# A change to a kernel

A Trainium2 kernel in Tile for eight cores. Each change is traced through the code before it is run; then its result is given, and at the end why.

## The inputs

From the reference program:

~~~python
kernel_name = 'mk_adj_ffn_d1_adj_r2_f63699'
~~~

The reference program's inputs, by name, type and shape, before any split over the cores:

~~~text
x: bfloat16 [16, 512, 128]
adj: bfloat16 [16, 512, 512]
L0_gnn_Wq: bfloat16 [128, 128]
L0_gnn_Wk: bfloat16 [128, 128]
L0_gnn_Wv: bfloat16 [128, 128]
L0_gnn_Wo: bfloat16 [128, 128]
L0_gnn_bo: bfloat16 [128]
L0_ffn_router_w: bfloat16 [8, 128]
L0_ffn_w1: bfloat16 [8, 341, 128]
L0_ffn_w2: bfloat16 [8, 128, 341]
L0_ffn_w3: bfloat16 [8, 341, 128]
~~~

## The kernel

This version passes the check below. Lines that stand in the diff are not repeated here, as marked.

~~~python
from concourse import mybir
from concourse.libnrt import PhysicalAddress, get_dma_mask_from_physical, logical_to_physical_core_id
from concourse.masks import make_identity
BF = mybir.dt.bfloat16
F32 = mybir.dt.float32
U32 = mybir.dt.uint32
ALU = mybir.AluOpType
ACT = mybir.ActivationFunctionType
AX = mybir.AxisListType
SH = ("core_a", "core_b", "hbm")
GROUPS = [list(range(8))]
H = 341
# ... lines 13 to 18 stand in the diff
        "x": (SH, None, None),
        "adj": (SH, None, None),
        "L0_ffn_w1": (SH, None, None),
        "L0_ffn_w2": (SH, None, None),
        "L0_ffn_w3": (SH, None, None),
    }
def kernel(tc, ins, outs):
# ... lines 26 to 36 stand in the diff
        rw = cp.tile([8, 128], BF, name="rw")
        bo_b = cp.tile([128, 128], BF, name="bo_b")
        adj_sb = cp.tile([128, 2, 4, 512], BF, name="adj_sb")
# ... lines 40 to 51 stand in the diff
            w = ins["L0_ffn_" + n]
            SP.dma_start(out=w13[:, i, 0:2], in_=w[0, 0:256].rearrange("(k p) c -> p k c", p=128))
            SP.dma_start(out=w13[0:85, i, 2], in_=w[0, 256:341])
        SP.dma_start(out=w2n[:], in_=ins["L0_ffn_w2"][0])
        SP.dma_start(out=wn[:, 3], in_=ins["L0_gnn_Wo"][:, :])
        SP.dma_start(out=rw[:], in_=ins["L0_ffn_router_w"][:, :])
# ... lines 58 to 118 stand in the diff
            for g in range(2):
                PE.transpose(
                    pw4[:, g * 128 : g * 128 + 128], wo_pad[:, g].rearrange("p h d -> p (h d)"), ident[:]
                )
# ... lines 123 to 129 stand in the diff
            for t in range(4):
# ... lines 131 to 227 stand in the diff
                    pd[:, t * 4 : t * 4 + 4], ob[:, t * 128 : t * 128 + 128], sel4[:], start=(t == 0), stop=(t == 3)
                )
            rf = wp.tile([128, 16], F32, name="rf", tag="rf")
            rd = wp.tile([128, 16, 32], BF, name="rd", tag="rd")
            V.reciprocal(rf[:], pd[:, 0:16])
            V.tensor_copy(rd[:], rf[:].rearrange("p (a o) -> p a o", o=1).to_broadcast([128, 16, 32]))
            for t in range(4):
                PE.matmul(
                    pd[:, 512 + t * 128 : 512 + t * 128 + 128],
                    rd[:, t * 4 : t * 4 + 4].rearrange("p h j -> p (h j)"),
                    ident[:],
                    start=(t == 0),
                    stop=(t == 3),
                )
# ... lines 242 to 248 stand in the diff
                for g in range(2):
                    PE.matmul(
                        p[:, t * 128 : t * 128 + 128],
                        oT[b, g][:, t * 128 : t * 128 + 128],
                        woT[:, g],
                        start=(n == 0),
# ... lines 255 to 303 stand in the diff
            V.tensor_tensor(
                gates[:, b], m1[:], z2[:].rearrange("p (t o) -> p t o", o=1).to_broadcast([128, 4, 8]), ALU.mult
# ... lines 306 to 312 stand in the diff
            SP.dma_start(
                out=gb[:, b],
# ... lines 315 to 360 stand in the diff
                    cc.wait_entry_barrier(synchronizes=[every[:, b, 1:8]])
                    inc = 0
                    for r in range(1, 8):
                        ph = logical_to_physical_core_id(arm.logical + r, arm.node_id_4, trn_type="TRN2")
                        inc += bin(get_dma_mask_from_physical(ph, root)).count("1")
                    cc.wait_inc(recv, inc, acquire=[every[:, b, 1:8]])
            SP.dma_start(
# ... lines 368 to 391 stand in the diff
~~~

## The check

Each version is built for the chip and then run in the instruction-level simulator with its race detector on. The run must end, and the outputs must be finite and agree with the reference within bounds. A version can fail by a data race, a semaphore race, a deadlock, NaN or inf, wrong values, a read of memory that it has not written, or a refusal by the build. The simulator fills memory that was never written with NaN and refuses most reads of bytes that still belong to an earlier tile. Tile gives a tile its slot at its first write; tiles of one tag take their slots in the order in which the code first writes them, while other ready work may be reordered; a deadlock over slots is found when the kernel is built. The race detector takes semaphore waits and drains, with what follows from them, as order. Queue order serves between TensorE's matmuls and transposes, except in the row-tile case below; on another engine it does not order a compute instruction's write after an earlier compute instruction's read, whatever the distance. It also counts as data races, when nothing orders them, two engines on one PSUM bank and 32-partition quadrant, reads included; two matmuls from different row tiles of one tiling mode into one bank and quadrant; and two Pool instructions in which different Q7 cores both read or both write the same 16 partitions, the cores being counted from each operand's start partition. A wait on an engine's compute instruction covers its earlier compute instructions. Most reads of SBUF or PSUM bytes last written under another tensor's name are refused, padding included.

## Change 1, to the kernel above

~~~diff
--- before.py
+++ after.py
@@ -13,6 +13,8 @@
 KT = [(0, 128), (128, 128), (256, 85)]
 W3O = 342
 W2O = 684
+SIG = 2.0**-59
+LSIG = 40.8956838
 WC = 1068
 def input_shard_spec():
     return {
@@ -26,11 +28,13 @@
     nc = tc.nc
     x, adj, out = ins["x"], ins["adj"], outs[0]
     V, S, G, PE, SP = nc.vector, nc.scalar, nc.gpsimd, nc.tensor, nc.sync
+    ET = mybir.EngineType
     with (
         tc.sbuf_pool(name="const", bufs=1) as cp,
         tc.sbuf_pool(name="work", bufs=3) as wp,
         tc.psum_pool(name="ps", bufs=3) as ps,
         tc.psum_pool(name="acc", bufs=2) as pa,
+        tc.manual_schedule(engines={ET.PE, ET.Activation, ET.DVE, ET.Pool}),
     ):
         x_sb = cp.tile([128, 2, 4, 128], BF, name="x_sb")
         wn = cp.tile([128, 4, 128], BF, name="wn")
@@ -40,12 +44,43 @@
         w13 = cp.tile([128, 2, 3, 128], BF, name="w13")
         w2n = cp.tile([128, H], BF, name="w2n")
         warm = cp.tile([128, 1], F32, name="warm")
+        ident = cp.tile([128, 128], BF, name="ident")
+        identf = cp.tile([128, 128], F32, name="identf")
+        mhalf = cp.tile([128, 4], F32, name="mhalf")
+        eps6 = cp.tile([128, 1], F32, name="eps6")
+        epsl = cp.tile([128, 1], F32, name="epsl")
+        sel4 = cp.tile([128, 4], BF, name="sel4")
+        krow = cp.tile([128, 1], F32, name="krow")
+        iota8i = cp.tile([128, 8], mybir.dt.int32, name="iota8i")
+        iota8 = cp.tile([128, 8], F32, name="iota8")
+        wqT = cp.tile([128, 2, 4, 32], BF, name="wqT")
+        wkT = cp.tile([128, 2, 4, 32], BF, name="wkT")
+        wvT = cp.tile([128, 128], BF, name="wvT")
+        wo_pad = cp.tile([128, 2, 4, 32], BF, name="wo_pad")
+        woT = cp.tile([128, 2, 128], BF, name="woT")
+        rwT = cp.tile([128, 8], F32, name="rwT")
+        wown = cp.tile([128, WC], BF, name="wown")
+        wall = cp.tile([128, 8, WC], BF, name="wall")
+        qT = cp.tile([128, 2, 2, 512], BF, name="qT")
+        kT = cp.tile([128, 2, 2, 512], BF, name="kT")
+        vp = cp.tile([128, 2, 4, 8, 32], BF, name="vp")
+        adjT = cp.tile([128, 2, 4, 512], BF, name="adjT")
+        nmT = cp.tile([128, 2, 512], BF, name="nmT")
+        x2 = cp.tile([128, 2, 4, 128], F32, name="x2")
+        xb = cp.tile([128, 2, 4, 128], F32, name="xb")
+        xn2T = cp.tile([128, 2, 512], BF, name="xn2T")
+        gd = nc.dram_tensor("gd", [2, 8, 4, 128], BF)
+        gb = cp.tile([128, 2, 4096], BF, name="gb")
+        gates = cp.tile([128, 2, 4, 8], BF, name="gates")
+        ys = cp.tile([128, 2, 512], BF, name="ys")
+        every = cp.tile([128, 2, 8, 512], BF, name="every")
         V.memset(warm[:], 0.0)
+        S.dma_start(out=wn[:, 0], in_=ins["L0_gnn_Wq"][:, :])
+        SP.dma_start(out=x_sb[:, 0], in_=x[0].rearrange("(p t) c -> p t c", t=4))
+        S.dma_start(out=wn[:, 1], in_=ins["L0_gnn_Wk"][:, :])
+        SP.dma_start(out=adj_sb[:, 0], in_=adj[0].rearrange("(p t) k -> p t k", t=4))
         S.activation(warm[:], warm[:], ACT.Exp)
-        SP.dma_start(out=x_sb[:, 0], in_=x[0].rearrange("(p t) c -> p t c", t=4))
-        for i, n in enumerate(["Wq", "Wk", "Wv"]):
-            S.dma_start(out=wn[:, i], in_=ins["L0_gnn_" + n][:, :])
-        SP.dma_start(out=adj_sb[:, 0], in_=adj[0].rearrange("(p t) k -> p t k", t=4))
+        SP.dma_start(out=wn[:, 2], in_=ins["L0_gnn_Wv"][:, :])
         SP.dma_start(out=x_sb[:, 1], in_=x[1].rearrange("(p t) c -> p t c", t=4))
         SP.dma_start(out=adj_sb[:, 1], in_=adj[1].rearrange("(p t) k -> p t k", t=4))
         for i, n in enumerate(["w1", "w3"]):
@@ -58,61 +93,57 @@
         SP.dma_start(
             out=bo_b[:], in_=ins["L0_gnn_bo"][:].rearrange("(o c) -> o c", o=1).to_broadcast([128, 128])
         )
-        ident = cp.tile([128, 128], BF, name="ident")
         make_identity(nc, ident[:])
-        identf = cp.tile([128, 128], F32, name="identf")
+        G.memset(mhalf[:], -0.5)
+        G.memset(eps6[:], 1e-6)
+        G.memset(epsl[:], 1e-6 * SIG)
+        V.memset(wqT[:], 0.0)
+        V.memset(wkT[:], 0.0)
+        V.memset(vp[:, 0], 0.0)
+        V.memset(vp[:, 0, :, :, 16:17], 1.0)
+        V.memset(nmT[:], 0.0)
+        i32 = ident[:].rearrange("p (h j) -> p h j", j=32)[:, :, 16]
         V.tensor_copy(identf[:], ident[:])
-        mhalf = cp.tile([128, 4], F32, name="mhalf")
-        G.memset(mhalf[:], -0.5)
-        eps6 = cp.tile([128, 1], F32, name="eps6")
-        G.memset(eps6[:], 1e-6)
-        sel4 = cp.tile([128, 4], BF, name="sel4")
-        V.tensor_copy(sel4[:], ident[:].rearrange("p (h j) -> p h j", j=32)[:, :, 16])
-        krow = cp.tile([128, 1], F32, name="krow")
-        V.tensor_reduce(krow[:], ident[:].rearrange("p (h j) -> p h j", j=32)[:, :, 16], AX.X, ALU.add)
-        iota8i = cp.tile([128, 8], mybir.dt.int32, name="iota8i")
-        G.iota(iota8i[:], pattern=[[1, 8]], base=0, channel_multiplier=0)
-        iota8 = cp.tile([128, 8], F32, name="iota8")
-        G.tensor_copy(iota8[:], iota8i[:])
+        V.tensor_copy(sel4[:], i32)
+        V.tensor_reduce(krow[:], i32, AX.X, ALU.add)
+        def late_consts():
+            G.memset(vp[:, 1], 0.0)
+            G.memset(vp[:, 1, :, :, 16:17], 1.0)
+            G.memset(wo_pad[:], 0.0)
+            G.memset(wown[:, 683:684], 0.0)
+            G.memset(wown[:, W2O + 256 : W2O + 384], 0.0)
+            G.iota(iota8i[:], pattern=[[1, 8]], base=0, channel_multiplier=0)
+            G.tensor_copy(iota8[:], iota8i[:])
         def psb(dt=F32, name="big"):
             n = 1024 if dt == F32 else 2048
             return ps.tile([128, n], dt, name=name, tag="big")
-        wqT = cp.tile([128, 2, 4, 32], BF, name="wqT")
-        wkT = cp.tile([128, 2, 4, 32], BF, name="wkT")
-        wvT = cp.tile([128, 128], BF, name="wvT")
-        G.memset(wqT[:], 0.0)
-        G.memset(wkT[:], 0.0)
-        pw = psb(BF, "pw")
-        for i in range(3):
-            PE.transpose(pw[:, i * 128 : i * 128 + 128], wn[:, i], ident[:])
-        V.tensor_scalar(
-            wqT[:, :, :, 0:16], pw[:, 0:128].rearrange("p (g h d) -> p g h d", g=2, d=16), 0.25, None, ALU.mult
-        )
-        V.tensor_copy(wkT[:, :, :, 0:16], pw[:, 128:256].rearrange("p (g h d) -> p g h d", g=2, d=16))
-        V.tensor_copy(wvT[:], pw[:, 256:384])
-        wo_pad = cp.tile([128, 2, 4, 32], BF, name="wo_pad")
-        woT = cp.tile([128, 2, 128], BF, name="woT")
-        rwT = cp.tile([128, 8], F32, name="rwT")
-        G.memset(wo_pad[:], 0.0)
-        wown = cp.tile([128, WC], BF, name="wown")
-        wall = cp.tile([128, 8, WC], BF, name="wall")
-        G.memset(wown[:], 0.0)
-        def prep_ffn():
+        def prep_qkv():
+            pw = psb(BF, "pw")
+            for i in range(2):
+                PE.transpose(pw[:, i * 128 : i * 128 + 128], wn[:, i], ident[:])
+            S.activation(
+                wqT[:, :, :, 0:16], pw[:, 0:128].rearrange("p (g h d) -> p g h d", g=2, d=16), ACT.Copy, scale=0.25
+            )
+            S.copy(wkT[:, :, :, 0:16], pw[:, 128:256].rearrange("p (g h d) -> p g h d", g=2, d=16))
+        def prep_v():
+            pw = psb(BF, "pwv")
+            PE.transpose(pw[:, 0:128], wn[:, 2], ident[:])
+            S.copy(wvT[:], pw[:, 0:128])
+        def prep_w13():
             pw2 = psb(BF, "pw2")
             for i in range(2):
                 for k, (o, n) in enumerate(KT):
                     PE.transpose(pw2[:, i * 342 + o : i * 342 + o + n], w13[0:n, i, k], ident[0:n, 0:n])
-            V.tensor_copy(wown[:, 0:341], pw2[:, 0:341])
-            V.tensor_copy(wown[:, 342:683], pw2[:, 342:683])
+            V.tensor_copy(
+                wown[:, 0:684].rearrange("p (a n) -> p a n", a=2)[:, :, 0:341],
+                pw2[:, 0:684].rearrange("p (a n) -> p a n", a=2)[:, :, 0:341],
+            )
+        def prep_w2():
             pw3 = psb(BF, "pw3")
             for k, (o, n) in enumerate(KT):
                 PE.transpose(pw3[0:n, k * 128 : k * 128 + 128], w2n[:, o : o + n], ident[:])
             V.tensor_copy(wown[:, W2O : W2O + 256], pw3[:, 0:256])
             V.tensor_copy(wown[0:85, W2O + 256 : W2O + 384], pw3[0:85, 256:384])
-            with tc.collective(replica_groups=GROUPS, shared_outs=[wall[:]], sems=1) as cc:
-                (recv,) = cc.sems
-                inc = cc.remote_dma_broadcast_einops(wall[:], wown[:], remote_sem=recv, repeat="R p f -> S p R f")
-                cc.wait_inc(recv, inc, acquire=[wall[:]])
         def prep_wo():
             V.tensor_copy(wo_pad[:, :, :, 0:16], wn[:, 3].rearrange("p (g h d) -> p g h d", g=2, d=16))
             pw4 = psb(BF, "pw4")
@@ -123,7 +154,7 @@
             PE.transpose(pw4[:, 256:264], rw[:], ident[0:8, 0:8])
             V.tensor_copy(woT[:], pw4[:, 0:256].rearrange("p (g c) -> p g c", g=2))
             V.tensor_copy(rwT[:], pw4[:, 256:264])
-        def layernorm(src, xn, tag):
+        def ln_stats(src, tag):
             st = wp.tile([128, 4, 6], F32, name="st" + tag, tag="st")
             mv = wp.tile([128, 4, 2], F32, name="mv" + tag, tag="mv")
             rs = wp.tile([128, 4], F32, name="rs" + tag, tag="rs")
@@ -131,97 +162,210 @@
                 V.bn_stats(st[:, t], src[:, t])
             for t in range(4):
                 V.bn_aggr(mv[:, t], st[:, t])
+            return mv, rs
+        def ln_rstd(mv, rs):
             G.tensor_scalar(rs[:], mv[:, :, 1], 1e-5, None, ALU.add)
             G.tensor_tensor(rs[:], rs[:], mhalf[:], ALU.pow)
+        def ln_apply(src, xn, mv, rs):
             for t in range(4):
                 V.tensor_scalar(xn[:, t], src[:, t], mv[:, t, 0:1], rs[:, t : t + 1], ALU.subtract, ALU.mult)
-        qT = cp.tile([128, 2, 2, 512], BF, name="qT")
-        kT = cp.tile([128, 2, 2, 512], BF, name="kT")
-        vp = cp.tile([128, 2, 4, 8, 32], BF, name="vp")
-        G.memset(vp[:], 0.0)
-        G.memset(vp[:, :, :, :, 16:17], 1.0)
-        adjT = cp.tile([128, 2, 4, 512], BF, name="adjT")
-        x2 = cp.tile([128, 2, 4, 128], F32, name="x2")
-        xn2T = cp.tile([128, 2, 512], BF, name="xn2T")
-        gd = nc.dram_tensor("gd", [2, 8, 4, 128], BF)
-        gb = cp.tile([128, 2, 4096], BF, name="gb")
-        gates = cp.tile([128, 2, 4, 8], BF, name="gates")
-        def qkv(b):
-            xnT = wp.tile([128, 512], BF, name="xnT")
-            xn = wp.tile([128, 4, 128], BF, name="xn", tag="xn")
-            layernorm(x_sb[:, b], xn, "a%d" % b)
+        xnT = {}
+        def ln1(b):
+            xnT[b] = wp.tile([128, 512], BF, name="xnT", tag="xnT", bufs=2)
+            xn = wp.tile([128, 4, 128], BF, name="xn", tag="xn", bufs=2)
+            mv, rs = ln_stats(x_sb[:, b], "a%d" % b)
+            ln_rstd(mv, rs)
+            return xn, mv, rs
+        def ln1b(b, a):
+            xn, mv, rs = a
+            ln_apply(x_sb[:, b], xn, mv, rs)
             pt = psb(BF, "pt")
             for t in range(4):
                 PE.transpose(pt[:, t * 128 : t * 128 + 128], xn[:, t], ident[:])
-            V.tensor_copy(xnT[:], pt[:, 0:512])
-            for g in range(2):
-                p = psb(F32, "pqk")
-                PE.matmul(p[:, 0:512], wqT[:, g].rearrange("p h d -> p (h d)"), xnT[:], start=True, stop=True)
-                PE.matmul(p[:, 512:1024], wkT[:, g].rearrange("p h d -> p (h d)"), xnT[:], start=True, stop=True)
+            V.tensor_copy(xnT[b][:], pt[:, 0:512])
+        def qk(b, g):
+            p = psb(F32, "pqk")
+            PE.matmul(p[:, 0:512], wqT[:, g].rearrange("p h d -> p (h d)"), xnT[b][:], start=True, stop=True)
+            PE.matmul(p[:, 512:1024], wkT[:, g].rearrange("p h d -> p (h d)"), xnT[b][:], start=True, stop=True)
+            if b == 0:
+                S.copy(qT[:, g, b], p[:, 0:512])
+            else:
+                V.tensor_tensor(qT[:, g, b], p[:, 0:512], nmT[:, g], ALU.add)
+            V.tensor_scalar(kT[:, g, b], p[:, 512:1024], krow[:], None, ALU.add)
+        def vproj(b):
+            p = psb(F32, "pv")
+            for t in range(4):
+                PE.matmul(
+                    p[:, t * 128 : t * 128 + 128], xnT[b][:, t * 128 : t * 128 + 128], wvT[:], start=(t == 0), stop=(t == 3)
+                )
+            V.tensor_copy(vp[:, b, :, :, 0:16], p[:, 0:512].rearrange("p (t h d) -> p t h d", t=4, d=16))
+        def adj_prep(b, half, eng):
+            p = psb(BF, "padj")
+            for kk in range(2):
+                kt = half * 2 + kk
+                for qt in range(4):
+                    PE.transpose(
+                        p[:, (kk * 4 + qt) * 128 : (kk * 4 + qt) * 128 + 128],
+                        adj_sb[:, b, qt].rearrange("p (k t) -> p t k", t=4)[:, kt],
+                        ident[:],
+                    )
+            d = adjT[:, b, half * 2 : half * 2 + 2].rearrange("p a q -> p (a q)")
+            if eng is S:
+                S.activation(d, p[:, 0:1024], ACT.Identity, bias=epsl[:], scale=SIG)
+            else:
+                V.tensor_scalar(d, p[:, 0:1024], 1e-6, SIG, ALU.add, ALU.mult)
+        def score_flag():
+            pg = psb(F32, "pgram")
+            for i, w in enumerate((wqT, wkT)):
+                for g in range(2):
+                    m = w[:, g].rearrange("p h d -> p (h d)")
+                    PE.matmul(
+                        pg[:, (i * 2 + g) * 128 : (i * 2 + g) * 128 + 128], m, m, start=(i + g == 0), stop=(i + g == 2)
+                    )
+            rr = cp.tile([128, 4], F32, name="rr")
+            for h in range(4):
+                V.tensor_reduce(
+                    rr[h * 32 : h * 32 + 32, :],
+                    pg[h * 32 : h * 32 + 32, 0:512].rearrange("p (a n) -> p a n", a=4)[:, :, h * 32 : h * 32 + 32],
+                    AX.X,
+                    ALU.add,
+                    apply_absolute_value=True,
+                )
+            for i in range(4):
+                PE.matmul(
+                    pg[0:1, 512 + i * 128 : 640 + i * 128], rr[:, i : i + 1], identf[:], start=(i == 0), stop=(i == 3)
+                )
+            r2 = cp.tile([1, 2], F32, name="r2")
+            fl = cp.tile([1, 1], mybir.dt.int32, name="fl")
+            V.tensor_reduce(r2[:], pg[0:1, 512:1024].rearrange("p (a n) -> p a n", a=2), AX.X, ALU.max)
+            V.tensor_scalar(fl[:], r2[:, 0:1], r2[:, 1:2], 0.0615, ALU.mult, ALU.is_gt)
+            rv = nc.values_load(
+                fl[:],
+                engines=(ET.PE, ET.Activation, ET.DVE),
+                min_val=0,
+                max_val=1,
+                skip_runtime_bounds_check_because="the comparison writes 0 or 1",
+            )
+            return rv
+        def true_max():
+            for b in range(2):
                 if b == 0:
-                    S.copy(qT[:, g, b], p[:, 0:512])
+                    q_, k_ = qT[:, :, 0], kT[:, :, 0]
                 else:
-                    V.tensor_copy(qT[:, g, b], p[:, 0:512])
-                V.tensor_scalar(kT[:, g, b], p[:, 512:1024], krow[:], None, ALU.add)
-            p = psb(F32, "pv")
-            for t in range(4):
-                PE.matmul(
-                    p[:, t * 128 : t * 128 + 128], xnT[:, t * 128 : t * 128 + 128], wvT[:], start=(t == 0), stop=(t == 3)
-                )
-            V.tensor_copy(vp[:, b, :, :, 0:16], p[:, 0:512].rearrange("p (t h d) -> p t h d", t=4, d=16))
-        def adj_prep(b):
-            for half in range(2):
-                p = psb(BF, "padj")
-                for kk in range(2):
-                    kt = half * 2 + kk
-                    for qt in range(4):
+                    mv, rs = ln_stats(x_sb[:, 1], "f")
+                    V.tensor_scalar(rs[:], mv[:, :, 1], 1e-5, None, ALU.add)
+                    S.activation(rs[:], rs[:], ACT.Sqrt)
+                    V.reciprocal(rs[:], rs[:])
+                    xn = wp.tile([128, 4, 128], BF, name="xnm", tag="xn", bufs=2)
+                    ln_apply(x_sb[:, 1], xn, mv, rs)
+                    pt = psb(BF, "ptm")
+                    for t in range(4):
+                        PE.transpose(pt[:, t * 128 : t * 128 + 128], xn[:, t], ident[:])
+                    xm = wp.tile([128, 512], BF, name="xm", tag="xm", bufs=1)
+                    V.tensor_copy(xm[:], pt[:, 0:512])
+                    qkm = wp.tile([128, 2, 2, 512], BF, name="qkm", tag="qkm", bufs=1)
+                    for g in range(2):
+                        p = psb(F32, "pqkm")
+                        for i, w in enumerate((wqT, wkT)):
+                            PE.matmul(
+                                p[:, i * 512 : i * 512 + 512],
+                                w[:, g].rearrange("p h d -> p (h d)"),
+                                xm[:],
+                                start=True,
+                                stop=True,
+                            )
+                            V.tensor_copy(qkm[:, i, g], p[:, i * 512 : i * 512 + 512])
+                    q_, k_ = qkm[:, 0], qkm[:, 1]
+                nmn = wp.tile([128, 4, 2, 4, 32], BF, name="nmn", tag="nmn", bufs=1)
+                V.memset(nmn[:], 0.0)
+                for t in range(4):
+                    la = wp.tile([128, 512], F32, name="la", tag="la", bufs=2)
+                    S.activation(la[:], adj_sb[:, b, t], ACT.Ln, bias=eps6[:])
+                    mx = wp.tile([128, 8], F32, name="mx", tag="mx", bufs=2)
+                    for g in range(2):
+                        for h in range(4):
+                            p = psb(F32, "psm")
+                            PE.matmul(
+                                p[:, 0:512],
+                                q_[h * 32 : h * 32 + 32, g, t * 128 : t * 128 + 128],
+                                k_[h * 32 : h * 32 + 32, g],
+                                start=True,
+                                stop=True,
+                            )
+                            sm = wp.tile([128, 512], F32, name="sm", tag="sm", bufs=2)
+                            V.tensor_tensor(
+                                sm[:].rearrange("q (t p) -> q t p", t=4),
+                                p[:, 0:512].rearrange("q (t p) -> q t p", t=4),
+                                la[:].rearrange("q (p t) -> q t p", t=4),
+                                ALU.add,
+                            )
+                            V.tensor_reduce(mx[:, g * 4 + h : g * 4 + h + 1], sm[:], AX.X, ALU.max)
+                    V.tensor_scalar(
+                        nmn[:, t, :, :, 16], mx[:].rearrange("p (g h) -> p g h", g=2), -1.0, LSIG, ALU.mult, ALU.add
+                    )
+                for g in range(2):
+                    p = psb(BF, "pnm")
+                    for t in range(4):
                         PE.transpose(
-                            p[:, (kk * 4 + qt) * 128 : (kk * 4 + qt) * 128 + 128],
-                            adj_sb[:, b, qt].rearrange("p (k t) -> p t k", t=4)[:, kt],
-                            ident[:],
+                            p[:, t * 128 : t * 128 + 128], nmn[:, t, g].rearrange("p h j -> p (h j)"), ident[:]
                         )
-                d = adjT[:, b, half * 2 : half * 2 + 2].rearrange("p a q -> p (a q)")
-                if b == 0 and half == 0:
-                    S.activation(d, p[:, 0:1024], ACT.Identity, bias=eps6[:])
-                else:
-                    V.tensor_scalar(d, p[:, 0:1024], 1e-6, None, ALU.add)
+                    if b == 0:
+                        V.tensor_tensor(qT[:, g, 0], qT[:, g, 0], p[:, 0:512], ALU.add)
+                    else:
+                        V.tensor_copy(nmT[:, g], p[:, 0:512])
+            S.activation(warm[:], warm[:], ACT.Exp)
         oT = {}
-        unit = [0]
-        def att(b, g):
-            po = pa.tile([128, 512], F32, name="po", tag="acc")
-            for kt in range(4):
-                pr = wp.tile([128, 4, 512], BF, name="pr", tag="pr")
-                for hp in range(2):
-                    p = psb(F32, "ps")
-                    for hh in range(2):
-                        h = hp * 2 + hh
-                        PE.matmul(
-                            p[:, hh * 512 : hh * 512 + 512],
-                            kT[h * 32 : h * 32 + 32, g, b, kt * 128 : kt * 128 + 128],
-                            qT[h * 32 : h * 32 + 32, g, b],
-                            start=True,
-                            stop=True,
-                        )
-                    ex = wp.tile([128, 2, 512], BF, name="ex", tag="ex")
-                    S.activation(ex[:].rearrange("p a q -> p (a q)"), p[:], ACT.Exp)
-                    unit[0] += 1
-                    E = G if unit[0] % 5 in (1, 3) else V
-                    E.tensor_tensor(
-                        pr[:, hp * 2 : hp * 2 + 2],
-                        ex[:],
-                        adjT[:, b, kt : kt + 1].to_broadcast([128, 2, 512]),
-                        ALU.mult,
-                    )
-                for h in range(4):
-                    PE.matmul(
-                        po[h * 32 : h * 32 + 32, :],
-                        vp[:, b, kt, g * 4 + h],
-                        pr[:, h],
-                        start=(kt == 0),
-                        stop=(kt == 3),
-                    )
+        po = {}
+        sp_ = {}
+        pr_ = {}
+        UN = [(b, g, kt, hp) for b in range(2) for g in range(2) for kt in range(4) for hp in range(2)]
+        def smat(i):
+            if i >= 32:
+                return
+            b, g, kt, hp = UN[i]
+            p = psb(F32, "ps")
+            for hh in range(2):
+                h = hp * 2 + hh
+                PE.matmul(
+                    p[:, hh * 512 : hh * 512 + 512],
+                    kT[h * 32 : h * 32 + 32, g, b, kt * 128 : kt * 128 + 128],
+                    qT[h * 32 : h * 32 + 32, g, b],
+                    start=True,
+                    stop=True,
+                )
+            sp_[i] = p
+        def expu(i):
+            b, g, kt, hp = UN[i]
+            if hp == 0:
+                pr_[i // 2] = wp.tile([128, 4, 512], BF, name="pr", tag="pr")
+            ex = wp.tile([128, 2, 512], BF, name="ex", tag="ex", bufs=4)
+            S.activation(ex[:].rearrange("p a q -> p (a q)"), sp_.pop(i)[:], ACT.Exp)
+            E = G if i in POOLU else V
+            E.tensor_tensor(
+                pr_[i // 2][:, hp * 2 : hp * 2 + 2],
+                ex[:],
+                adjT[:, b, kt : kt + 1].to_broadcast([128, 2, 512]),
+                ALU.mult,
+            )
+        def pv(j):
+            if j < 0:
+                return
+            b, g, kt, _ = UN[2 * j]
+            if kt == 0:
+                po[b, g] = pa.tile([128, 512], F32, name="po", tag="acc")
+            pr = pr_.pop(j)
+            for h in range(4):
+                PE.matmul(
+                    po[b, g][h * 32 : h * 32 + 32, :],
+                    vp[:, b, kt, g * 4 + h],
+                    pr[:, h],
+                    start=(kt == 0),
+                    stop=(kt == 3),
+                )
+        nrm = {}
+        def norm_a(b, g):
             ob = wp.tile([128, 512], BF, name="ob", tag="ob")
-            V.tensor_copy(ob[:], po[:])
+            V.tensor_copy(ob[:], po[b, g][:])
             pd = psb(F32, "pd")
             for t in range(4):
                 PE.matmul(
@@ -242,7 +386,12 @@
             o = wp.tile([128, 512], BF, name="o", tag="o", bufs=4)
             V.tensor_tensor(o[:], ob[:], pd[:, 512:1024], ALU.mult)
             oT[b, g] = o
-        def post(b):
+        pst = {}
+        def post_xb(b):
+            G.tensor_tensor(
+                xb[:, b], x_sb[:, b], bo_b[:].rearrange("p (o c) -> p o c", o=1).to_broadcast([128, 4, 128]), ALU.add
+            )
+        def post_a(b):
             p = psb(F32, "pwo")
             n = 0
             for t in range(4):
@@ -255,49 +404,51 @@
                         stop=(n == 7),
                     )
                     n += 1
-            xb = wp.tile([128, 4, 128], F32, name="xb", tag="xb")
-            G.tensor_tensor(xb[:], x_sb[:, b], bo_b[:].rearrange("p (o c) -> p o c", o=1).to_broadcast([128, 4, 128]), ALU.add)
-            V.tensor_tensor(x2[:, b], xb[:], p[:, 0:512].rearrange("p (t c) -> p t c", t=4), ALU.add)
-            xnf = wp.tile([128, 4, 128], F32, name="xnf", tag="xnf")
-            layernorm(x2[:, b], xnf, "b%d" % b)
+            V.tensor_tensor(x2[:, b], xb[:, b], p[:, 0:512].rearrange("p (t c) -> p t c", t=4), ALU.add)
+            mv, rs = ln_stats(x2[:, b], "b%d" % b)
+            ln_rstd(mv, rs)
+            pst[b] = (mv, rs)
+        def post_b(b):
+            xnf = wp.tile([128, 4, 128], F32, name="xnf", tag="xnf", bufs=2)
+            ln_apply(x2[:, b], xnf, *pst[b])
             pt = psb(F32, "pt2")
             for t in range(4):
                 PE.transpose(pt[:, t * 128 : t * 128 + 128], xnf[:, t], identf[:])
-            xfT = wp.tile([128, 512], F32, name="xfT", tag="xfT")
+            xfT = wp.tile([128, 512], F32, name="xfT", tag="xfT", bufs=2)
             S.copy(xfT[:], pt[:, 0:512])
             V.tensor_copy(xn2T[:, b], pt[:, 0:512])
+            pst[b] = xfT
+        def post_c(b):
+            xfT = pst[b]
             pl = psb(F32, "pl")
             for t in range(4):
                 PE.matmul(
                     pl[:, t * 8 : t * 8 + 8], xfT[:, t * 128 : t * 128 + 128], rwT[:], start=(t == 0), stop=(t == 3)
                 )
-            lg = wp.tile([128, 4, 8], F32, name="lg", tag="lg")
-            tv = wp.tile([128, 4, 8], F32, name="tv", tag="tv")
-            ti = wp.tile([128, 4, 8], U32, name="ti", tag="ti")
-            tf = wp.tile([128, 4, 8], F32, name="tf", tag="tf")
+            T = lambda n: wp.tile([128, 4, 8], F32, name=n, tag=n, bufs=2)
+            lg, tv, tf, ee, et, er, m1, m2 = [T(n) for n in ("lg", "tv", "tf", "ee", "et", "er", "m1", "m2")]
+            ti = wp.tile([128, 4, 8], U32, name="ti", tag="ti", bufs=2)
             V.tensor_copy(lg[:].rearrange("p t e -> p (t e)"), pl[:, 0:32])
             for t in range(4):
                 V.max(tv[:, t], lg[:, t])
                 V.max_index(ti[:, t], tv[:, t], lg[:, t])
+            V.tensor_tensor(ee[:], lg[:], tv[:, :, 0:1].to_broadcast([128, 4, 8]), ALU.subtract)
+            S.activation(et[:], ee[:], ACT.Tanh, scale=0.5)
             V.tensor_copy(tf[:], ti[:])
-            ee = wp.tile([128, 4, 8], F32, name="ee", tag="ee")
-            V.tensor_tensor(ee[:], lg[:], tv[:, :, 0:1].to_broadcast([128, 4, 8]), ALU.subtract)
-            et = wp.tile([128, 4, 8], F32, name="et", tag="et")
-            er = wp.tile([128, 4, 8], F32, name="er", tag="er")
-            S.activation(et[:], ee[:], ACT.Tanh, scale=0.5)
-            V.tensor_scalar(er[:], et[:], -1.0, 1.0, ALU.mult, ALU.add)
-            V.reciprocal(er[:], er[:])
-            V.scalar_tensor_tensor(ee[:], et[:], 1.0, er[:], ALU.add, ALU.mult)
-            zz = wp.tile([128, 4], F32, name="zz", tag="zz")
-            V.tensor_reduce(zz[:], ee[:], AX.X, ALU.add)
-            m1 = wp.tile([128, 4, 8], F32, name="m1", tag="m1")
-            m2 = wp.tile([128, 4, 8], F32, name="m2", tag="m2")
             i8 = iota8[:].rearrange("p (o e) -> p o e", o=1).to_broadcast([128, 4, 8])
             V.tensor_tensor(m1[:], i8, tf[:, :, 0:1].to_broadcast([128, 4, 8]), ALU.is_equal)
             V.tensor_tensor(m2[:], i8, tf[:, :, 1:2].to_broadcast([128, 4, 8]), ALU.is_equal)
             V.tensor_tensor(m1[:], m1[:], m2[:], ALU.add)
+            pst[b] = (ee, et, er, m1)
+        def post_d(b):
+            ee, et, er, m1 = pst[b]
+            V.tensor_scalar(er[:], et[:], -1.0, 1.0, ALU.mult, ALU.add)
+            V.reciprocal(er[:], er[:])
+            V.scalar_tensor_tensor(ee[:], et[:], 1.0, er[:], ALU.add, ALU.mult)
+            zz = wp.tile([128, 4], F32, name="zz", tag="zz", bufs=2)
+            V.tensor_reduce(zz[:], ee[:], AX.X, ALU.add)
             V.tensor_tensor(m1[:], m1[:], ee[:], ALU.mult)
-            z2 = wp.tile([128, 4], F32, name="z2", tag="z2")
+            z2 = wp.tile([128, 4], F32, name="z2", tag="z2", bufs=2)
             V.tensor_reduce(z2[:], m1[:], AX.X, ALU.add)
             V.scalar_tensor_tensor(z2[:], zz[:], 1e-9, z2[:], ALU.mult, ALU.add)
             V.reciprocal(z2[:], z2[:])
@@ -306,7 +457,7 @@
             )
             pg = psb(BF, "pg")
             PE.transpose(pg[0:32, 0:128], gates[:, b].rearrange("p t e -> p (t e)"), ident[:])
-            gt = wp.tile([32, 128], BF, name="gt", tag="gt")
+            gt = wp.tile([32, 128], BF, name="gt", tag="gt", bufs=2)
             V.tensor_copy(gt[:], pg[0:32, 0:128])
             for t in range(4):
                 SP.dma_start(out=gd[b, :, t], in_=gt[t * 8 : t * 8 + 8])
@@ -315,46 +466,61 @@
                 in_=gd[b : b + 1].rearrange("o e t p -> o (e t p)").to_broadcast([128, 4096]),
             )
         py = {}
-        def ffn_expert(b, e):
-            if e == 0:
+        FT = [(b, e, k) for b in range(2) for e in range(8) for k in range(3)]
+        xg_ = {}
+        ph_ = {}
+        hh_ = {}
+        def xgate(b, e, eng):
+            xg = wp.tile([128, 512], BF, name="xg", tag="xg", bufs=4)
+            eng.tensor_tensor(xg[:], xn2T[:, b], gb[:, b, e * 512 : e * 512 + 512], ALU.mult)
+            xg_[b, e] = xg
+        def ffn_in(i):
+            if i >= 48:
+                return
+            b, e, k = FT[i]
+            o, n = KT[k]
+            ph = psb(F32, "ph")
+            PE.matmul(ph[0:n, 0:512], wall[:, e, o : o + n], xn2T[:, b], start=True, stop=True)
+            PE.matmul(ph[0:n, 512:1024], wall[:, e, W3O + o : W3O + o + n], xg_[b, e][:], start=True, stop=True)
+            ph_[i] = ph
+        def ffn_act(i):
+            b, e, k = FT[i]
+            o, n = KT[k]
+            ph = ph_.pop(i)
+            sl = wp.tile([128, 512], BF, name="sl", tag="sl")
+            S.activation(sl[0:n], ph[0:n, 0:512], ACT.Silu)
+            hh = wp.tile([128, 512], BF, name="hh", tag="hh")
+            V.tensor_tensor(hh[0:n], sl[0:n], ph[0:n, 512:1024], ALU.mult)
+            hh_[i] = hh
+        def ffn_out(i):
+            b, e, k = FT[i]
+            o, n = KT[k]
+            if e == 0 and k == 0:
                 py[b] = pa.tile([128, 512], F32, name="py", tag="acc")
-            xg = wp.tile([128, 512], BF, name="xg", tag="xg")
-            E = G if e % 2 == 1 else V
-            E.tensor_tensor(xg[:], xn2T[:, b], gb[:, b, e * 512 : e * 512 + 512], ALU.mult)
-            for k, (o, n) in enumerate(KT):
-                ph = psb(F32, "ph")
-                PE.matmul(ph[0:n, 0:512], wall[:, e, o : o + n], xn2T[:, b], start=True, stop=True)
-                PE.matmul(ph[0:n, 512:1024], wall[:, e, W3O + o : W3O + o + n], xg[:], start=True, stop=True)
-                sl = wp.tile([128, 512], BF, name="sl", tag="sl")
-                S.activation(sl[0:n], ph[0:n, 0:512], ACT.Silu)
-                hh = wp.tile([128, 512], BF, name="hh", tag="hh")
-                V.tensor_tensor(hh[0:n], sl[0:n], ph[0:n, 512:1024], ALU.mult)
-                for t in range(4):
-                    PE.matmul(
-                        py[b][:, t * 128 : t * 128 + 128],
-                        hh[0:n, t * 128 : t * 128 + 128],
-                        wall[0:n, e, W2O + k * 128 : W2O + k * 128 + 128],
-                        start=(e == 0 and k == 0 and t == 0),
-                        stop=(e == 7 and k == 2 and t == 3),
-                    )
-        ys = cp.tile([128, 2, 512], BF, name="ys")
-        every = cp.tile([128, 2, 8, 512], BF, name="every")
-        G.memset(every[:].bitcast(F32), 0.0)
-        def final(b, cc):
+            hh = hh_.pop(i)
+            for t in range(4):
+                PE.matmul(
+                    py[b][:, t * 128 : t * 128 + 128],
+                    hh[0:n, t * 128 : t * 128 + 128],
+                    wall[0:n, e, W2O + k * 128 : W2O + k * 128 + 128],
+                    start=(e == 0 and k == 0 and t == 0),
+                    stop=(e == 7 and k == 2 and t == 3),
+                )
+        def final_send(b, cc):
             V.tensor_tensor(ys[:, b], py[b][:], x2[:, b].rearrange("p t c -> p (t c)"), ALU.add)
-            V.tensor_copy(every[:, b, 0], ys[:, b])
+            G.tensor_copy(every[:, b, 0], ys[:, b])
             recv = cc.sems[b]
-            for arm in tc.SwitchCoreId([mybir.EngineType.Pool], n=256):
+            for arm in tc.SwitchCoreId([ET.Pool], n=256):
                 rank = arm.logical % 8
                 root = logical_to_physical_core_id(arm.logical - rank, arm.node_id_4, trn_type="TRN2")
                 if rank:
-                    pa = PhysicalAddress.from_phys(root, node_id=arm.node_id_4)
+                    pa_ = PhysicalAddress.from_phys(root, node_id=arm.node_id_4)
                     cc.remote_dma(
                         every[:, b, rank],
                         ys[:, b],
                         remote_sem=recv,
-                        pid=pa.pnc,
-                        routing_id=pa.rid,
+                        pid=pa_.pnc,
+                        routing_id=pa_.rid,
                         dma_engine_mask=get_dma_mask_from_physical(arm.pa.phys, root),
                     )
                 else:
@@ -368,24 +534,104 @@
                 out=out.rearrange("(r b) (p t) c -> b p r (t c)", b=2, t=4)[b],
                 in_=every[:, b],
             )
-        qkv(0)
-        adj_prep(0)
-        att(0, 0)
-        qkv(1)
-        adj_prep(1)
-        att(0, 1)
-        prep_wo()
-        prep_ffn()
-        post(0)
-        att(1, 0)
-        att(1, 1)
+        POOLU = {2, 6, 10, 14, 18, 22, 26, 30}
+        a0 = ln1(0)
+        prep_qkv()
+        late_consts()
+        ln1b(0, a0)
+        rv = score_flag()
+        qk(0, 0)
+        qk(0, 1)
+        adj_prep(0, 0, S)
+        for arm in tc.Switch({ET.PE: rv, ET.Activation: rv, ET.DVE: rv}, 2):
+            if arm == 1:
+                true_max()
+        smat(0)
+        smat(1)
+        prep_v()
+        vproj(0)
+        st = {}
+        def at(i):
+            if i == 0:
+                adj_prep(0, 1, V)
+            elif i == 3:
+                st["a1"] = ln1(1)
+            elif i == 5:
+                ln1b(1, st["a1"])
+            elif i == 7:
+                qk(1, 0)
+            elif i == 8:
+                vproj(1)
+            elif i == 9:
+                qk(1, 1)
+            elif i == 10:
+                norm_a(0, 0)
+            elif i == 11:
+                prep_w13()
+            elif i == 12:
+                prep_w2()
+            elif i == 13:
+                adj_prep(1, 0, V)
+            elif i == 14:
+                prep_wo()
+            elif i == 15:
+                adj_prep(1, 1, V)
+                post_xb(0)
+            elif i == 18:
+                norm_a(0, 1)
+            elif i == 19:
+                post_a(0)
+            elif i == 22:
+                post_b(0)
+            elif i == 23:
+                post_c(0)
+            elif i == 24:
+                post_d(0)
+            elif i == 26:
+                norm_a(1, 0)
+                G.memset(every[:].bitcast(F32), 0.0)
+        def step(i):
+            expu(i)
+            smat(i + 2)
+            if i % 2 == 1:
+                pv((i - 3) // 2)
+            at(i)
+        for i in range(13):
+            step(i)
+        with tc.collective(replica_groups=GROUPS, shared_outs=[wall[:]], sems=1) as cc:
+            (recv,) = cc.sems
+            inc = cc.remote_dma_broadcast_einops(wall[:], wown[:], remote_sem=recv, repeat="R p f -> S p R f")
+            for i in range(13, 30):
+                step(i)
+            cc.wait_inc(recv, inc, acquire=[wall[:]])
+        step(30)
+        step(31)
+        pv(15)
+        xgate(0, 0, V)
+        xgate(0, 1, V)
+        xgate(0, 2, V)
+        post_xb(1)
         with tc.collective(replica_groups=GROUPS, shared_outs=[every[:]], sems=2) as cc:
-            for e in range(4):
-                ffn_expert(0, e)
-            post(1)
-            for e in range(4, 8):
-                ffn_expert(0, e)
-            final(0, cc)
-            for e in range(8):
-                ffn_expert(1, e)
-            final(1, cc)
+            ffn_in(0)
+            norm_a(1, 1)
+            ffn_in(1)
+            for i in range(48):
+                ffn_act(i)
+                b, e, k = FT[i]
+                if k == 0:
+                    n = b * 8 + e + 3
+                    if n < 16:
+                        xgate(n // 8, n % 8, V if n == 8 else G)
+                if i == 1:
+                    post_a(1)
+                elif i == 3:
+                    post_b(1)
+                elif i == 5:
+                    post_c(1)
+                elif i == 7:
+                    post_d(1)
+                ffn_in(i + 2)
+                ffn_out(i)
+                if i == 23:
+                    final_send(0, cc)
+            final_send(1, cc)
~~~

### Trace

1. The diff, hunk by hunk.
 - Constants: `SIG`, `LSIG` are added.
 - Context: `tc.manual_schedule` fixes the order on PE, Activation, DVE and Pool.
 - Tiles: the const tiles move to the top; `epsl`, `nmT`, `xb` are new. DMAs of `wn`, `x_sb`, `adj_sb` are reordered.
 - Setup: memsets move between V and G. `G.memset(wown[:], 0.0)` goes; `late_consts` clears `wown[:, 683:684]` and `wown[:, W2O + 256 : W2O + 384]`.
 - Weights: `prep_qkv`, `prep_v`, `prep_w13`, `prep_w2` replace the old preparation; the `wall` broadcast moves to the main sequence.
 - Attention: layernorm is split; `score_flag`, a `tc.Switch` and `true_max` are new; `smat`/`expu`/`pv` form a software pipeline over tags `big`, `ex`, `pr`, `acc`.
 - Post: split in five, with several tags at `bufs=2`.
 - FFN: `xgate`, `ffn_in`, `ffn_act`, `ffn_out` are pipelined over 48 units; `xg` has four slots.
 - End: `final_send` copies `every[:, b, 0]` on G; `every` is cleared at unit 26.

2. Scale. 59·ln 2 = 40.8957, equal to `LSIG`. `adjT` becomes (adj + 1e-6)·2^-59, through `epsl` = 1e-6·SIG on ScalarE or add-then-multiply on V. The factor enters numerator and denominator of the softmax alike, and bf16 has the exponent range for 2^-59. `epsl` is written by `G.memset(epsl[:], 1e-6 * SIG)` before `adj_prep`. The scale cancels.

3. Does `psb` deadlock under a fixed order? One `big` tile is 4 KiB, two banks; three slots take six banks and `acc` two more, eight in all. Before step 0, `smat(0)` and `smat(1)` hold two, and `prep_v`, `vproj(0)` use the third in turn. Step i reads tile i in `expu(i)`, writes tile i+2, then `at(i)` uses one temporary at a time (two in sequence at most, each evacuated before the next is needed). Middle trip 13: tiles 14 and 15 live, `padj` third. Last: `smat(32)` returns. FFN: `ph0`, `pd`, `ph1`, then `ffn_act(0)` frees `ph0`, `pwo` takes a slot and `ffn_in(2)` another. Every slot request follows the reader that frees it in program order.

4. Tags `pr` and `acc`. `pr` j is written at unit 2j and read by `pv(j)` at unit 2j+3; j+2 starts at 2j+4, so at most two are live of three. `po[0,1]` starts at `pv(4)`, unit 11, after `norm_a(0, 0)` at unit 10, whose last matmuls `pv(3)` are at unit 9. `po[1,0]` starts at unit 19 after `norm_a(0, 1)` at 18; `po[1,1]` at 27 after `norm_a(1, 0)` at 26. `py[1]` starts at trip 24, after `final_send(0, cc)` at 23. No cycle.

5. `xg` has four slots. Tiles 0, 1, 2 come before the loop, trip 0 writes 3, trip 3 writes 4 into slot 0, whose last reader is `ffn_in(2)` at trip 0. `ffn_in(3)` at trip 1 finds tile 1. `xgate` for n = 8 comes at trip 15, after `post_d(1)` at trip 7 issues the `gb` DMA.

6. `score_flag`. The Gram matmuls write four disjoint 128-column blocks of bank 0; only i = g = 0 has `start`, so the Trainium skill's rule that the first matmul clears the bits of the bank and later ones overwrite clear bits gives four separate products. All use a 128-row array, so no row-tile conflict. `rr` is complete after four quadrant reductions; the M = 1 matmuls write bank 1. `fl` is written before `values_load`. `true_max` uses only PE, S and V, the Switch's three engines, and each of its score tiles is a separate `psb` tile. If the arm does not run, `nmT` holds zeros from `V.memset(nmT[:], 0.0)`.

7. Padding of `vp`, `wo_pad`, `wqT`, `wkT`: each is cleared whole before its partial writes (`vp[:, 0]` on V, `vp[:, 1]` on G). `every` is still cleared whole, before its collective. These have writers for every byte.

8. Padding of `wown`, WC = 1068 columns. Who writes each column before the broadcast?
 - `prep_w13`: `wown[:, 0:684].rearrange("p (a n) -> p a n", a=2)[:, :, 0:341]`. With n = 342, a = 0 writes 0 to 340, and a = 1 writes 342 to 682.
 - `late_consts`: 683, and 940 to 1067.
 - `prep_w2`: 684 to 939 on all partitions, and 940 to 1067 on 85 partitions.
 Column 341 is in none of these. The old `G.memset(wown[:], 0.0)` was its only writer, and it is removed.

9. Is column 341 read? `cc.remote_dma_broadcast_einops(wall[:], wown[:], remote_sem=recv, ...)` takes the full tile, so column 341 on all 128 partitions is a DMA source. `wown` is in a `bufs=1` pool under its own name, and no printed line of the changed regions gives it other contents. The matmuls read `wall` at 0 to 340, 342 to 682 and from 684, so the gap would not spoil the sums. Yet the read itself takes place on each core, on every schedule, and the check fails most reads of unwritten memory; the bytes are NaN.

10. Remaining places. The `wall` wait `cc.wait_inc(recv, inc, acquire=[wall[:]])` still precedes the first `ffn_in`, with no `wall` reader in steps 13 to 29. In `final_send`, the `every` memset at unit 26 and the copy are both on tracked tiles ahead of the output DMA. `G.tensor_copy` reads SBUF only, so Pool touches no PSUM; the `expu` multiply on G reads `ex` and `adjT`, both SBUF.

11. Weighing. Slots, banks, waits and the data-dependent branch close. The one certain fault is column 341 of `wown`, left without a writer and read whole by the weight broadcast. The forecast is a refused read of never-written memory at that DMA; NaN carried in `wall` is the second label for the same bytes, and a pass would need the DMA's source to go unchecked.

Verdict before the run: it reads memory that it has not written, or goes out of bounds (chance of passing: 9 in 100).

### Result

The version read memory that it had not written, or went out of bounds.

~~~text
concourse.bass_interp.WorkerFailure: Worker process crashed during simulation: 1 (exit code 1), 3 (exit code 1), 4 (exit code 1), 5 (exit code 1), 8 (exit code 1)
Worker 1 raised RuntimeError: Attempt to read data for sbuf tensor wown_131 (id: 29) accessed memory that's partially uninitialized
(The other workers' errors are in this exception's `raised`, and on stderr.)
~~~

## Trying a fix

Steps 8 and 9 already name it: the message's `wown_131` is the tile `wown`, and its "partially uninitialized" bytes are column 341 on 128 partitions, unwritten once `G.memset(wown[:], 0.0)` went. The repair gives that column a writer in `late_consts`, beside the one for column 683.

~~~diff
--- before.py
+++ after.py
@@ -111,4 +111,5 @@
             G.memset(vp[:, 1, :, :, 16:17], 1.0)
             G.memset(wo_pad[:], 0.0)
+            G.memset(wown[:, 341:342], 0.0)
             G.memset(wown[:, 683:684], 0.0)
             G.memset(wown[:, W2O + 256 : W2O + 384], 0.0)
~~~

Columns 0 to 340, 341, 342 to 682, 683, 684 to 939 and 940 to 1067 now all have a writer before the broadcast reads `wown`. The new memset touches one column that no other instruction writes, needs no space and runs on Pool in `late_consts`, long before unit 13. The risk is a second fault hidden so far, in the Switch, the fixed order or the cross-core sends, since the run ended at the first broadcast. Chance of passing: 77 in 100.

The patched version passed the check.

The run confirms that column 341 was the only unwritten part of `wown` that the check refused, and that the rest of change 1 passes it; the patched version was not run on a chip. The memset fills bytes that are broadcast but that no matmul reads, so the outputs are as before: it quiets the check. It takes back no part of the change beyond the clear of that one column.

## Why change 1 failed

The deciding rule is the check's own: most reads of memory that the version has not written fail, this broadcast's read of its source among them, padding included, whether or not a result depends on them. Before the change one clear of the whole tile protected the broadcast's full-width read.

On a chip the stale column would be copied into `wall` and never used, as the column ranges of the matmuls show. By the code only the checker objects.

The trace in hindsight. Step 8 decided it, and step 9 names the read that the check refuses.

Step 3 has one false order: "`ffn_act(0)` frees `ph0`, `pwo` takes a slot and `ffn_in(2)` another". In the loop `ffn_in(2)` is called in trip 0, while `post_a(1)`, which makes `pwo`, is called in trip 1 after `ffn_act(1)`. The slots still suffice: `ffn_act(0)` frees that of `ph0`, and `pd` has had its last reader within `norm_a(1, 1)`.

The failing run settles step 11's doubt that the DMA's source might go unchecked. That run got past the build, where a deadlock over slots is found, but it ended before its outputs could be compared. The patched version, which adds one memset, passed, so the slots, `xg` and `score_flag` hide no fault that the check finds.

To carry over. When a clear of a whole tile is replaced by clears of its gaps, list every column's writer against the widest reader, here a broadcast of the full tile; a strided copy into padded halves leaves one gap per half.
